# A change to a kernel

A Trainium2 kernel in raw Bass for eight cores. Each change is traced through the code before it is run; then its result is given, and at the end why.

## The inputs

From the reference program:

~~~python
kernel_name = 'mk_recurrent_d1_jaxref_1024_9c03bb'
def setup_inputs(seed: int = 0):
    np.random.seed(seed)
    _w = jnp.asarray
    def _L0_attn_setup():
        import jax, jax.numpy as jnp
        import numpy as np
        EMBED_DIM = 1024
        NUM_HEADS = 16
        HEAD_DIM = EMBED_DIM // NUM_HEADS
        BATCH = 2
        SEQ = 2048
        key = jax.random.key(seed)
        ks = jax.random.split(key, 9)
        f16 = jnp.float16
        def w(k):
            return (jax.random.normal(k, (EMBED_DIM, EMBED_DIM), dtype=jnp.float32) * 0.02).astype(f16)
        def b(k):
            return (jax.random.normal(k, (EMBED_DIM,), dtype=jnp.float32) * 0.02).astype(f16)
        hidden = (jax.random.normal(ks[0], (BATCH, SEQ, EMBED_DIM), dtype=jnp.float32) * 0.5).astype(f16)
        return {'hidden_states': hidden, 'wq': w(ks[1]), 'bq': b(ks[2]), 'wk': w(ks[3]), 'bk': b(ks[4]), 'wv': w(ks[5]), 'bv': b(ks[6]), 'wo': w(ks[7]), 'bo': b(ks[8])}
    _L0_attn_in = _L0_attn_setup()
    def _L0_ffn_setup():
        import jax, jax.numpy as jnp
        import numpy as np
        R = 64
        key = jax.random.key(seed)
        k1, k2, k3 = jax.random.split(key, 3)
        B, S, D_IN, D_OUT = (8, 4096, 1024, 1024)
        x = jax.random.normal(k1, (B, S, D_IN), dtype=jnp.float32)
        weight = jax.random.normal(k2, (D_OUT, D_IN), dtype=jnp.float32) * (1.0 / np.sqrt(D_IN))
        disha = jax.random.normal(k3, (R, D_OUT), dtype=jnp.float32) * 0.01
        return {'x': x, 'weight': weight, 'disha': disha}
    _L0_ffn_in = _L0_ffn_setup()
    _d = {
        "L0_attn_hidden_states": _L0_attn_in["hidden_states"],
        "L0_attn_wq": _L0_attn_in["wq"],
        "L0_attn_bq": _L0_attn_in["bq"],
        "L0_attn_wk": _L0_attn_in["wk"],
        "L0_attn_bk": _L0_attn_in["bk"],
        "L0_attn_wv": _L0_attn_in["wv"],
        "L0_attn_bv": _L0_attn_in["bv"],
        "L0_attn_wo": _L0_attn_in["wo"],
        "L0_attn_bo": _L0_attn_in["bo"],
        "L0_ffn_weight": _L0_ffn_in["weight"],
        "L0_ffn_disha": _L0_ffn_in["disha"],
    }
    _x0 = _d["L0_attn_hidden_states"]
    _d["L0_attn_hidden_states"] = jax.random.normal(jax.random.fold_in(jax.random.key(seed), 1), (8, 2048, 1024), dtype=_x0.dtype)
    del _x0
    return _d
~~~

## The kernel

This version passes the check below. Parts that the changes do not touch are left out, as marked.

~~~python
import numpy as np
import concourse.bass as bass
import concourse.mybir as mybir
from concourse.bass_utils import run_bass_kernel_spmd
from contextlib import ExitStack
F32 = mybir.dt.float32
F16 = mybir.dt.float16
AF = mybir.ActivationFunctionType
ALU = mybir.AluOpType
T, E, H, D = 2048, 1024, 16, 64
NP = 128
NTT = T // NP
ECH = E // NP
NTC = 4
NPAIR = H // 2
QW = 32
NPF = 8
LOG_SET = "natural_log_exp_and_others"
EXP_SET = "exp_and_others"
def fills():
    out = []
    for tc in range(NTC):
        for p in range(NPAIR):
            out += [(tc, [(p, sc, 0, 0)]) for sc in range(4 * tc + 1)]
            out.append((tc, [(p, 4 * tc + 1, NP, NP), (p, 4 * tc + 3, 3 * NP, 0)]))
            if p % 2 == 0:
                out.append((tc, [(p, 4 * tc + 2, 2 * NP, 2 * NP), (p + 1, 4 * tc + 2, 2 * NP, 0)]))
    return out
FILLS = fills()
BS = [(f, f + 1) for f in range(0, len(FILLS), 2)]
def pieces():
    out, left = [], None
    for f, (tc, units) in enumerate(FILLS):
        p = units[0][0]
        out.append((f, tc, p, [u for u in units if u[0] == p]))
        if left:
            out.append(left)
            left = None
        if units[-1][0] != p:
            left = (f, tc, p + 1, units[1:])
    return out
PIECES = pieces()
FIRST = {}
LAST = {}
FREED = {}
# ... lines 46 to 51 left out
def lowest(f):
    return min(col for _, _, _, col in FILLS[f][1])
def diagonal(f):
    tc, units = FILLS[f]
    return sorted(col // NP for _, sc, _, col in units if sc >= 4 * tc)
def kq(tc, *pairs):
    return [(k, tc, p) for p in pairs for k in "KQ"]
GSPLIT = 18
def mix(a, b):
    keyed = [((i + 0.5) / len(a), 0, x) for i, x in enumerate(a)] + [((i + 0.5) / len(b), 1, x) for i, x in enumerate(b)]
    return [x for _, _, x in sorted(keyed, key=lambda y: y[:2])]
def tile_order():
    v = {(c, h): [("V", t, h) for t in range(4 * c, 4 * c + 4)] for c in range(NTC) for h in range(2)}
    g = [("G", t, h) for t in range(NTT) for h in range(2)]
    o = [("O", t, h) for t in range(NTT) for h in range(2)]
    out = v[0, 0] + kq(0, 0)
    out += kq(0, 1, 2) + v[0, 1] + kq(0, 3, 4, 5, 6, 7) + v[1, 0] + kq(1, 0, 1)
    out += kq(1, 2) + mix(kq(1, 3) + v[1, 1] + kq(1, 4, 5, 6, 7), g[0:8]) + v[2, 0] + kq(2, 0, 1)
    out += mix(kq(2, 2, 3) + v[2, 1] + kq(2, 4, 5, 6, 7), g[8:10]) + mix(g[10:GSPLIT] + v[3, 0], []) + kq(3, 0, 1)
    out += mix(kq(3, 2, 3) + v[3, 1] + kq(3, 4), g[GSPLIT:]) + kq(3, 5, 6, 7) + o
    return out
PACE = {0: 24.0, 1: 10.4, 2: 8.0, 3: 5.5}
ADD_BY_POOL = (24, 26, 28)
EARLY = [("V", 2, 0), ("V", 3, 0)]
WINDOW = 4
LANDED = [(0.25, 4.0), (0.33, 4.3), (0.58, 7.2), (0.83, 8.2), (1.08, 9.5), (1.33, 10.9), (1.58, 11.6), (2.08, 13.0), (2.33, 13.9), (2.9, 15.7)]
WARM = 12
def chunks(t):
    return ECH + (t[0] == "O" and t[1] >= 12)
class Plan:
    def __init__(self):
# ... lines 83 to 88 left out
        self.bank = {}
        self.before = {}
# ... lines 91 to 102 left out
    def job(self, engine, token, us, rank, *after):
        self.waiting[engine].append([rank, len(self.waiting[engine]), token, us, list(after)])
    def side_work(self):
# ... lines 106 to 109 left out
        for i, token in enumerate([("X", 0), ("CST",), ("X", 1), ("WVA",), ("X", 2), ("WV", 0, 0), ("X", 3), ("WV", 0, 1), ("BV",),
                                   ("WQK", 0), ("WQK", 1), ("WQK", 2), ("WV", 1, 0), ("WV", 1, 1)]):
            job("SP", token, 0.45, i)
        for tt in range(4, NTT):
            job("SP", ("X", tt), 0.45, 13 if tt < 8 else 30, ("LNA", tt - 4))
        job("SP", ("D2",), 0.9, 16, ("K", 0, 2))
        for i in range(3, 32):
            job("SP", ("WQK", i), 0.45, 15, ("Q", (i - 3) // 8, (i - 3) % 8))
        for i in range(2 * ECH):
            job("SP", ("WL", i), 0.45, 17, *([("WEFF", i - 2)] if i >= 2 else [("Q", 0, 2)]))
        for tt in range(4, NTT):
            job("SP", ("XT", tt), 0.45, 5, ("LNA", tt))
        job("SP", ("WO",), 0.45, 6, ("G", NTT - 1, 0), ("G", NTT - 1, 1))
        job("SP", ("BO",), 0.45, 6, ("EV", "V", NTT - 1, 1))
        for tt in range(NTT):
            if tt >= 12:
                after = kq(3, *range(NPAIR)) + [(k, t, h) for k in "VG" for t in range(12, 16) for h in range(2)]
# ... lines 127 to 130 left out
            job("SP", ("XR", tt), 0.45, 20, *after)
        for m in range(2 * NTT):
            job("SP", ("STO", m), 0.45, 10, ("ADD", m))
        for tt in range(NTT):
            late = [("Q", tt // 4 - 1, 2 + tt % 4)] if tt >= 8 else []
            first = [("LNA", tt - 1)] if tt == 1 else [("LNA", tt - 2)] if tt >= 2 else []
# ... lines 137 to 149 left out
        job("DVE", ("D2H",), 0.7, 21, ("D2",))
        for i in range(2 * ECH):
            job("DVE", ("WEFF", i), 0.75, 22, ("WL", i), ("D2H",))
        for f in range(len(FILLS)):
# ... lines 154 to 188 left out
    def ready(self, after):
        t = 0.0
        for a in after:
            if a not in self.done:
                return None
            t = max(t, self.done[a])
        return t
    def pick(self, engine):
# ... lines 197 to 207 left out
        return (first, best[2]) if best else None
    def tile_needs(self, t, ec):
        kind, i, j = t
        half = ec // 4
        if kind == "V":
            return [("EVT", i, half) if i < 4 else ("XT", i), ("WVA",) if j == 0 and ec < 2 else ("WV", j, half)]
        if kind in "KQ":
            return [("EVT", x, half) if x < 4 else ("XT", x) for x in range(4 * i, 4 * i + 4)] + [("WQK", 8 * i + j)]
        if kind == "G":
            return [("EVT", i, half) if i < 4 else ("XT", i), ("WEFF", 2 * ECH - 1)]
        e = ec - (i >= 12)
        return [("WO",), ("N4", 8 * (i // 4) + e)] if e >= 0 else [("BO",)]
    def pe_choices(self):
        out = []
        now = self.free["PE"]
        def add(rank, what, on, after, slack):
            t = self.ready(after)
            if t is not None:
                out.append((max(now, t + slack), rank, what, on))
        taken = {self.bank[x] for x, _ in self.open}
        n, half = divmod(self.number.get("T", 0), 2)
        if n < 4:
            add(0, "T", (n, half), [("LNA", n), ("CST",)] + ([("EVT", n - 2, half)] if n >= 2 else []), 0.1)
        b = self.next_s
        if b < len(BS):
            after = [("EV", x, FILLS[f][0], u[0]) for f in BS[b] for u in FILLS[f][1] for x in "KQ"]
            early = 0.0
            if b:
                after += [("E", f) for f in BS[b - 1]]
                if all(a in self.done for a in after):
                    early = min(0.225, self.done[after[-1]] - self.done[after[-2]])
            add(1 if self.chunks >= self.quota[b] else 4, "S", b, after, 0.1 - early)
        n = self.next_pv
        if n < len(PIECES):
# ... lines 242 to 246 left out
            elif n == 0:
                after += [("EV",) + t for t in EARLY]
            add(2, "PV", n, after, 0.2)
        for n, ec in self.open:
            add(3, "MM", n, self.tile_needs(self.tiles[n], ec), 0.1)
        for place, n in enumerate(self.left[:WINDOW]):
            t = self.tiles[n]
# ... lines 254 to 256 left out
            for k in banks:
                if k not in taken:
# ... lines 259 to 263 left out
                    if t[0] == "G" and t[1] < 13 and t[1] > 0:
                        c = (t[1] - 1) // 4
                        after += [x for x in kq(c, *range(8))] + [(w, t[1] - 1, h) for w in "VG" for h in range(2)]
                    add(3.5 + place * 0.02 + k * 0.002, "NEW", (n, k), after, 0.1)
        return out
    def pe_run(self, start, what, on):
# ... lines 270 to 312 left out
    def walk(self):
        while True:
# ... lines 315 to 326 left out
            if engine == "PE":
                c = min((c for c in choices if c[0] <= first + 0.01), key=lambda c: c[1])
                self.pe_run(c[0], c[2], c[3])
                continue
            start, at = starts[engine]
            _, _, token, us, _ = self.waiting[engine].pop(at)
# ... lines 333 to 353 left out
def build_program():
    nc = bass.Bass("TRN2", target_bir_lowering=False)
    plan = Plan()
    TILES = plan.tiles
    x_d = nc.dram_tensor("x", [T, E], F16, kind="ExternalInput").ap()
    wqk_d = nc.dram_tensor("wqk", [NPAIR, NP, 2 * ECH * NP], F16, kind="ExternalInput").ap()
    wv_d = nc.dram_tensor("wv", [2, NP, ECH, 512], F16, kind="ExternalInput").ap()
    wo_d = nc.dram_tensor("wo", [NP, ECH, E], F16, kind="ExternalInput").ap()
    wT_d = nc.dram_tensor("wT", [E, E], F32, kind="ExternalInput").ap()
    disha_d = nc.dram_tensor("disha", [64, E], F32, kind="ExternalInput").ap()
    bv_d = nc.dram_tensor("bv", [NP, E], F16, kind="ExternalInput").ap()
    bo_d = nc.dram_tensor("bo", [NP, E], F16, kind="ExternalInput").ap()
    cst_d = nc.dram_tensor("cst", [NP, 2 * NP + 2 * ECH], F16, kind="ExternalInput").ap()
    out_d = nc.dram_tensor("out", [T, E], F32, kind="ExternalOutput").ap()
# ... lines 368 to 370 left out
    def at(name, shape, dtype, off=None):
        nonlocal used
        per = int(np.prod(shape[1:])) * mybir.dt.size(dtype)
        if off is None:
            off = used
            used += (per + 31) // 32 * 32
        assert base + off + per <= top, (name, off, per, top - base)
        return nc.alloc_sbuf_tensor_at(name, shape, dtype, offset=base + off)
    KT = at("KT", [NP, ECH, T], F16)
    V = at("V", [NP, NTT, E], F16)
    XG = at("XG", [NP, NTT + 1, ECH, NP], F16)
    o_QA = used
    QA = [at(f"QA{i}", [NP, ECH, 512], F16) for i in range(NTC - 1)]
    o_weff = used
    Weff = at("Weff", [NP, ECH, E], F16)
    wo = at("wo_sb", [NP, ECH, E], F16, o_weff)
    o_wv = used
    wv = at("wv_sb", [NP, 2, ECH, 512], F16)
    QA.append(at("QA3", [NP, ECH, 512], F16, o_wv))
    o_wqk = used
    wqk = [at(f"wqk{i}", [NP, 2, ECH, NP], F16) for i in range(3)]
    PT = at("PT", [NP, NPF, 2, 512], F16)
    xin = [at(f"xin{i}", [NP, E], F16) for i in range(4)]
# ... lines 394 to 397 left out
    R = at("R", [NP, 512], F32)
    G15 = at("G15", [NP, E], F16)
    cst = at("cst_sb", [NP, 2 * NP + 2 * ECH], F16)
    eye, bqk16 = cst[:, 0:NP], cst[:, 2 * NP:2 * NP + 2 * ECH]
    ones = at("ones", [NP, QW], F16)
    part = at("part", [NP, NP], F16)
    o_bvo = used
    bvb = at("bvb", [NP, E], F16)
    bob = at("bob", [NP, E], F16, o_bvo)
    st6 = [at(f"st6_{i}", [NP, 12], F32) for i in range(2)]
    mv = [at(f"mv_{i}", [NP, 2], F32) for i in range(2)]
    lnv = [at(f"lnv_{i}", [NP, 1], F32) for i in range(2)]
    rstd = [at(f"rstd_{i}", [NP, 1], F32) for i in range(2)]
    epsc = at("epsc", [NP, 1], F32)
    half = at("half", [NP, 1], F32)
    R16 = at("R16", [NP, 16], F32)
    bqk = at("bqk", [NP, 2 * ECH], F32)
    wbuf = [at(f"wbuf{i}", [NP, 512], F32, o_QA + 2 * 8192 + 2048 * i) for i in range(2)]
    D2 = at("D2", [NP, E], F32, o_QA + 2 * 8192 + 4096)
    xb = [at(f"xb{i}", [NP, 512], F32, o_wv + 8192 + 2048 * i) for i in range(4)]
    xb += [at(f"xb{4 + i}", [NP, 512], F32, o_wqk + 2048 * i if i < 6 else o_QA + 2048 * (i - 6)) for i in range(8)]
    def out_buffer(m):
        return xb[m % 4] if m < 24 else xb[4 + m - 24]
    def gate(tt, h):
        if tt < 13:
            return XG[:, tt, 4 * h:4 * h + 4, :].rearrange("p a b -> p (a b)")
        return (xn[0], xn[1], G15)[tt - 13][:, h * 512:(h + 1) * 512]
    def residual(tt):
        return XG[:, tt + 1, :, :].rearrange("p a b -> p (a b)") if tt >= 12 else xin[tt % 4][:]
    def keys(tc, ec):
        return XG[:, 4 * tc + 1:4 * tc + 5, ec, :]
    def nth(engine, kind):
        return {t[1:]: i + 1 for i, t in enumerate(x for x in plan.order[engine] if x[0] == kind)}
    n_ev = {k: {t[2:]: i + 1 for i, t in enumerate(x for x in plan.order["DVE"] if x[0] == "EV" and x[1] == k)} for k in "KQV"}
    n_eva = {t[1:]: i + 1 for i, t in enumerate(x for x in plan.order["ACT"] if x[0] == "EV")}
    n_gm, n_om, n_th = nth("DVE", "GM"), nth("DVE", "OM"), nth("ACT", "TH")
    n_mask, n_og = nth("POOL", "MASK"), nth("DVE", "OG")
    n_st = {t: i + 1 for i, t in enumerate(x for x in plan.order["DVE"] if x[0] in ("SA", "STAT"))}
    n_add = {m: v for e in ("DVE", "POOL") for (m,), v in nth(e, "ADD").items()}
    ends = [x[1] for x in plan.order["PE"] if x[0] == "MM" and x[2] == chunks(TILES[x[1]]) - 1]
    n_tile = {TILES[n]: i + 1 for i, n in enumerate(ends)}
    last_use = max(v for (k, i, j), v in n_tile.items() if k in "KQ" and i == 3 or k in "VG" and i >= 12)
    by_th = [t[1:] for t in plan.order["ACT"] if t[0] == "TH"]
    by_om = [t[1] for t in plan.order["DVE"] if t[0] == "OM"]
    assert [t[1:] for t in plan.order["DVE"] if t[0] == "GM"] == by_th
    assert by_om == list(range(2 * NTT))
    with ExitStack() as ctx:
        e = ctx.enter_context
        PSS = e(nc.psum_tensor("PSS", [NP, 4, 512], F32))
        PSO = e(nc.psum_tensor("PSO", [NP, 512], F32))
        PSR = e(nc.psum_tensor("PSR", [NP, 512], F32))
        PSF = e(nc.psum_tensor("PSF", [NP, 2, 512], F32))
        sem = lambda n: e(nc.semaphore(n))
        s_con, s_bv, s_bo, s_d2 = (sem(n) for n in ("s_con", "s_bv", "s_bo", "s_d2"))
        s_wv = [[sem(f"s_wv{h}{i}") for i in range(2)] for h in range(2)]
        s_wo, s_wva = sem("s_wo"), sem("s_wva")
        s_wqk = [sem(f"s_wqk{i}") for i in range(3)]
        s_wt = [sem(f"s_wt{i}") for i in range(2)]
        s_x = [sem(f"s_x{i}") for i in range(4)]
        s_xl = [sem(f"s_xl{i}") for i in range(4)]
        s_xt = [sem(f"s_xt{i}") for i in range(4)]
        s_cst, s_d2h, s_weff, s_bqk = sem("s_cst"), sem("s_d2h"), sem("s_weff"), sem("s_bqk")
        s_st, s_mv, s_ln, s_rstd, s_xn = (sem(n) for n in ("s_st", "s_mv", "s_ln", "s_rstd", "s_xn"))
        s_ve, s_rstdp = sem("s_ve"), sem("s_rstdp")
        s_t, s_evt = sem("s_t"), [sem(f"s_evt{i}") for i in range(2)]
        s_tile = sem("s_tile")
        s_ev = {k: sem(f"s_ev{k}") for k in "VKQ"}
        s_th, s_gm, s_om = sem("s_th"), sem("s_gm"), sem("s_om")
        s_s, s_exp, s_mask, s_pv = sem("s_s"), sem("s_exp"), sem("s_mask"), sem("s_pv")
        s_n1, s_n2, s_n3, s_nrm = (sem(n) for n in ("s_n1", "s_n2", "s_n3", "s_nrm"))
        s_og, s_addv, s_addp, s_eva = (sem(n) for n in ("s_og", "s_addv", "s_addp", "s_eva"))
        s_out = [sem(f"s_out{i}") for i in range(4)]
        s_outlast = sem("s_outlast")
        block = e(nc.Block())
        def ps(n):
            b = plan.bank[n]
            return PSF[:, b, :] if b < 2 else PSS[:, b - 2, :] if b < 6 else (PSO, PSR)[b - 6][:]
        psT = [PSS.ap().bitcast(F16)[:, i, 0:512] for i in range(4)]
        def tri(blocks):
            return bass.AP(cst.ap().tensor, cst.ap().offset + NP, [list(cst.ap().ap[0]), [0, 2], [0, blocks], [1, NP]])
        @block.sync
        def sync_program(sp):
            for t in plan.order["SP"]:
                if t[0] == "X":
                    tt = t[1]
                    if tt >= 4:
                        sp.wait_ge(s_xn, tt - 3)
                    sp.dma_start(out=xin[tt % 4][:], in_=x_d[tt * NP:(tt + 1) * NP, :]).then_inc(s_x[tt % 4], 16)
                elif t[0] == "CST":
                    sp.dma_start(out=cst[:], in_=cst_d).then_inc(s_con, 16)
                elif t[0] == "BV":
                    sp.dma_start(out=bvb[:], in_=bv_d).then_inc(s_bv, 16)
                elif t[0] == "WVA":
                    sp.dma_start(out=wv[:, 0, 0:2], in_=wv_d[0][:, 0:2]).then_inc(s_wva, 16)
                elif t == ("WV", 0, 0):
                    sp.dma_start(out=wv[:, 0, 2:4], in_=wv_d[0][:, 2:4]).then_inc(s_wv[0][0], 16)
                elif t[0] == "WV":
                    _, h, i = t
                    sp.dma_start(out=wv[:, h, 4 * i:4 * i + 4], in_=wv_d[h][:, 4 * i:4 * i + 4]).then_inc(s_wv[h][i], 16)
                elif t[0] == "WQK":
                    c = t[1]
                    if c >= 3:
                        sp.wait_ge(s_tile, max(n_tile[k, (c - 3) // 8, (c - 3) % 8] for k in "KQ"))
                    sp.dma_start(out=wqk[c % 3][:], in_=wqk_d[c % 8].rearrange(
                        "p (a e o) -> p a e o", a=2, e=ECH)).then_inc(s_wqk[c % 3], 16)
                elif t[0] == "D2":
                    sp.wait_ge(s_tile, n_tile["K", 0, 2])
                    sp.dma_start(out=D2[0:64, :], in_=disha_d).then_inc(s_d2, 16)
                    sp.dma_start(out=D2[64:128, :], in_=disha_d).then_inc(s_d2, 16)
                elif t[0] == "WL":
                    i, ec, h = t[1], t[1] // 2, t[1] % 2
                    if i >= 2:
                        sp.wait_ge(s_weff, i - 1)
                    else:
                        sp.wait_ge(s_tile, n_tile["Q", 0, 2])
                    sp.dma_start(out=wbuf[h][:], in_=wT_d[ec * NP:(ec + 1) * NP, h * 512:(h + 1) * 512]).then_inc(s_wt[h], 16)
                elif t[0] == "XT":
                    tt = t[1]
                    sp.wait_ge(s_xn, tt + 1)
                    sp.dma_start_transpose(out=XG[:, tt + 1, :, :], in_=xn[tt % 2][:]).then_inc(s_xt[tt % 4], 16)
                elif t[0] == "WO":
                    sp.wait_ge(s_tile, max(n_tile["G", NTT - 1, h] for h in range(2)))
                    sp.dma_start(out=wo[:], in_=wo_d).then_inc(s_wo, 16)
                elif t[0] == "BO":
                    sp.wait_ge(s_ev["V"], 2 * NTT)
                    sp.dma_start(out=bob[:], in_=bo_d).then_inc(s_bo, 16)
                elif t[0] == "XR":
                    tt = t[1]
                    if tt >= 12:
                        sp.wait_ge(s_tile, last_use)
                        sp.dma_start(out=residual(tt), in_=x_d[tt * NP:(tt + 1) * NP, :]).then_inc(s_xl[tt - 12], 16)
                        continue
                    if tt < 4:
                        sp.wait_ge(s_xn, 12 + tt + 1)
                    else:
                        sp.wait_ge(s_addv, max(n_add[2 * (tt - 4) + h] for h in range(2)))
                    sp.dma_start(out=xin[tt % 4][:], in_=x_d[tt * NP:(tt + 1) * NP, :]).then_inc(s_x[tt % 4], 16)
                elif t[0] == "STO":
                    m = t[1]
                    tt, h = m // 2, m % 2
                    if m in ADD_BY_POOL:
                        sp.wait_ge(s_addp, n_add[m])
                    else:
                        sp.wait_ge(s_addv, n_add[m])
                    sp.dma_start(out=out_d[tt * NP:(tt + 1) * NP, h * 512:(h + 1) * 512],
                                 in_=out_buffer(m)[:]).then_inc(s_out[m % 4] if m < 24 else s_outlast, 16)
            for i in range(4):
                sp.wait_ge(s_out[i], 16 * 6)
            sp.wait_ge(s_outlast, 16 * 8)
        @block.tensor
        def tensor_program(pe):
            seen = {}
            def fresh(name, v):
                if seen.get(name, 0) >= v:
                    return False
                seen[name] = v
                return True
            def bank_free(who):
                t = plan.before[who]
                if t is None:
                    return
                if t[0] == "GM":
                    if fresh("gm", n_gm[t[1:]]):
                        pe.wait_ge(s_gm, n_gm[t[1:]])
                elif t[0] == "OM":
                    if fresh("om", n_om[t[1:]]):
                        pe.wait_ge(s_om, n_om[t[1:]])
                else:
                    evicted(*t[1:])
            def evicted(kind, i, j):
                if (kind, i, j) in n_eva:
                    if fresh("eva", n_eva[kind, i, j]):
                        pe.wait_ge(s_eva, n_eva[kind, i, j])
                elif fresh("ev" + kind, n_ev[kind][i, j]):
                    pe.wait_ge(s_ev[kind], n_ev[kind][i, j])
            def tokens(tt, half):
                if tt < 4:
                    if fresh(("evt", half), tt + 1):
                        pe.wait_ge(s_evt[half], tt + 1)
                elif fresh(("xt", tt % 4), 16 * (tt // 4)):
                    pe.wait_ge(s_xt[tt % 4], 16 * (tt // 4))
            pe.wait_ge(s_cst, 2)
            wide = part.ap()
            wide = bass.AP(wide.tensor, wide.offset, [list(wide.ap[0]), [0, 4], [1, NP]])
            psW = PSR[:].rearrange("p (a b) -> p a b", a=4)
            for i in range(WARM):
                pe.matmul(psW, part[:], wide, start=True, stop=True)
            pe.wait_ge(s_con, 16)
            for t in plan.order["PE"]:
                if t[0] == "W":
                    for i in range(t[1]):
                        pe.matmul(psW, part[:], wide, start=True, stop=True)
                elif t[0] == "T":
                    _, tt, half = t
                    if half == 0:
                        pe.wait_ge(s_xn, tt + 1)
                    if tt >= 2:
                        tokens(tt - 2, half)
                    for j in range(4 * half, 4 * half + 4):
                        ins = pe.transpose(psT[2 * (tt % 2) + half][:, j % 4 * NP:(j % 4 + 1) * NP], xn[tt % 2][:, j * NP:(j + 1) * NP], eye)
                    ins.then_inc(s_t, 1)
                elif t[0] == "MM":
                    _, n, ec = t
                    kind, i, j = TILES[n]
                    if ec == 0:
                        bank_free(n)
                        if 2 <= plan.bank[n] < 6 and fresh("exp", len(FILLS)):
                            pe.wait_ge(s_exp, len(FILLS))
                        if kind in "KQ":
                            c = 8 * i + j
                            if fresh(("wqk", c % 3), 16 * (c // 3 + 1)):
                                pe.wait_ge(s_wqk[c % 3], 16 * (c // 3 + 1))
                        if kind == "G" and fresh("weff", 2 * ECH):
                            pe.wait_ge(s_weff, 2 * ECH)
                    e = ec - (i >= 12)
                    if kind == "O" and e < 0 and fresh("bo", 16):
                        pe.wait_ge(s_bo, 16)
                    if kind == "O" and e >= 0 and fresh("wo", 16):
                        pe.wait_ge(s_wo, 16)
                    if ec % 4 == 0 and kind in "VG":
                        tokens(i, ec // 4)
                    if ec % 4 == 0 and kind in "KQ":
                        for tt in range(4 * i, 4 * i + 4):
                            tokens(tt, ec // 4)
                    if kind == "V" and j == 0 and ec == 0 and fresh("wva", 16):
                        pe.wait_ge(s_wva, 16)
                    if kind == "V" and ec == (2 if j == 0 and ec < 4 else ec // 4 * 4) and fresh(("wv", j, ec // 4), 16):
                        pe.wait_ge(s_wv[j][ec // 4], 16)
                    if kind == "O" and e >= 0 and fresh("nrm", 8 * (i // 4) + e + 1):
                        pe.wait_ge(s_nrm, 8 * (i // 4) + e + 1)
                    if kind == "V":
                        l, r = XG[:, i + 1, ec, :], wv[:, j, ec, :]
                    elif kind == "K":
                        l, r = wqk[(8 * i + j) % 3][:, 0, ec, :], keys(i, ec)
                    elif kind == "Q":
                        l, r = wqk[(8 * i + j) % 3][:, 1, ec, :], keys(i, ec)
                    elif kind == "G":
                        l, r = XG[:, i + 1, ec, :], Weff[:, ec, j * 512:(j + 1) * 512]
                    elif e < 0:
                        l, r = part[:], bob[:, j * 512:(j + 1) * 512]
                    else:
                        l, r = QA[i // 4][:, e, i % 4 * NP:(i % 4 + 1) * NP], wo[:, e, j * 512:(j + 1) * 512]
                    for q in range(4):
                        ins = pe.matmul(ps(n)[QW * q:QW * q + QW, :], l[:, QW * q:QW * q + QW], r, start=ec == 0, stop=ec == chunks(TILES[n]) - 1)
                    if ec == chunks(TILES[n]) - 1:
                        ins.then_inc(s_tile, 1)
                elif t[0] == "S":
                    for i, f in enumerate(BS[t[1]]):
                        tc, units = FILLS[f]
                        for u in units:
                            evicted("K", tc, u[0])
                            evicted("Q", tc, u[0])
                        if f >= 2 and fresh("exp", f - 1):
                            pe.wait_ge(s_exp, f - 1)
                        for p, sc, off, col in units:
                            for h in range(2):
                                ins = pe.matmul(PSS[:, 2 * i + h, col:col + 512 - off],
                                                KT[64 * h:64 * h + 64, p, sc * NP:(sc + 1) * NP],
                                                QA[tc][64 * h:64 * h + 64, p, off:512], start=True, stop=True)
                        ins.then_inc(s_s, 1)
                elif t[0] == "PV":
                    f, tc, p, units = PIECES[t[1]]
                    k = 8 * tc + p
                    head, tail = t[1] == FIRST[tc, p], t[1] == LAST[tc, p]
                    if t[1] == 0:
                        for tile in EARLY:
                            evicted(*tile)
                    if head and k > 0 and fresh("nrm", k):
                        pe.wait_ge(s_nrm, k)
                    if diagonal(f):
                        if fresh("mask", n_mask[f,]):
                            pe.wait_ge(s_mask, n_mask[f,])
                    elif fresh("exp", f + 1):
                        pe.wait_ge(s_exp, f + 1)
                    for _, sc, off, col in units:
                        evicted("V", sc, p // 4)
                        for q in range(4):
                            c = p * NP + D * (q % 2) + QW * (q // 2)
                            pe.matmul(PSO[QW * q:QW * q + QW, off:512], V[:, sc, c:c + QW],
                                      PT[:, f % NPF, q % 2, col:col + 512 - off], start=head, stop=tail and sc == units[-1][1])
                    for _, sc, off, col in units:
                        for q in range(4):
                            tiles = [t for t in ((0, 3), (1, 2))[q // 2] if t >= off // NP]
                            if tiles:
                                a = PT[:, f % NPF, q % 2, :].rearrange("p (t c) -> p t c", c=NP)
                                lo, hi = (t + (col - off) // NP for t in (tiles[0], tiles[-1]))
                                ins = pe.matmul(PSR[QW * q:QW * q + QW, 256 - NP * len(tiles):256], ones[:],
                                                a[:, lo:hi + 1:max(1, hi - lo), :], start=head,
                                                stop=tail and (sc == units[-1][1] or len(tiles) == 2))
                    ins.then_inc(s_pv, 1)
        @block.vector
        def vector_program(dve):
            for t in plan.order["DVE"]:
# ... lines 691 to 707 left out
                elif t[0] == "LNA":
# ... lines 709 to 713 left out
                    if tt >= 2:
                        if tt - 2 < 4:
                            dve.wait_ge(s_t, 2 * (tt - 1))
                        else:
                            dve.wait_ge(s_xt[(tt - 2) % 4], 16 * ((tt - 2) // 4))
                    dve.tensor_scalar(xn[tt % 2][:], xin[tt % 4][:], mv[tt % 2][:, 0:1], rstd[tt % 2][:],
                                      ALU.subtract, ALU.mult).then_inc(s_xn, 1)
                elif t[0] == "BQ":
                    dve.wait_ge(s_con, 16)
                    dve.tensor_copy(bqk[:], bqk16).then_inc(s_bqk, 1)
                elif t[0] == "D2H":
                    dve.wait_ge(s_d2, 32)
                    dve.tensor_scalar(D2[:], D2[:], 0.5, None, ALU.mult).then_inc(s_d2h, 1)
                elif t[0] == "WEFF":
                    i, ec, h = t[1], t[1] // 2, t[1] % 2
                    c = slice(h * 512, (h + 1) * 512)
                    if i == 0:
                        dve.wait_ge(s_d2h, 1)
                    dve.wait_ge(s_wt[h], 16 * (ec + 1))
                    dve.scalar_tensor_tensor(Weff[:, ec, c], wbuf[h][:], 0.5, D2[:, c], ALU.mult, ALU.add).then_inc(s_weff, 1)
                elif t[0] == "EV":
                    _, kind, i, j = t
                    n = TILES.index((kind, i, j))
                    if kind == "V" and i + j == 0:
                        dve.wait_ge(s_bv, 16)
                    dve.wait_ge(s_tile, n_tile[TILES[n]])
                    if kind == "V":
                        c = slice(j * 512, (j + 1) * 512)
                        dve.tensor_tensor(V[:, i, c], ps(n), bvb[:, c], ALU.add).then_inc(s_ev["V"], 1)
                    elif kind == "K":
                        dve.tensor_scalar(KT[:, j, i * 512:(i + 1) * 512], ps(n), bqk[:, j:j + 1], None,
                                          ALU.add).then_inc(s_ev["K"], 1)
                    else:
                        if i == 2 and j == 0:
                            dve.wait_ge(s_weff, 2 * ECH)
                        dve.tensor_scalar(QA[i][:, j, :], ps(n), bqk[:, 8 + j:9 + j], None, ALU.add).then_inc(s_ev["Q"], 1)
                elif t[0] == "GM":
                    _, tt, h = t
                    n = TILES.index(("G", tt, h))
                    dve.wait_ge(s_th, n_th[tt, h])
                    if tt in (13, 14):
                        dve.wait_ge(s_xt[(tt + 1) % 4 if tt == 13 else 3], 48)
                    dve.scalar_tensor_tensor(gate(tt, h), th[by_th.index((tt, h)) % 2][:], 1.0, ps(n),
                                             ALU.add, ALU.mult).then_inc(s_gm, 1)
                elif t[0] == "OM":
                    m = t[1]
                    tt, h = m // 2, m % 2
                    n = TILES.index(("O", tt, h))
                    dve.wait_ge(s_tile, n_tile["O", tt, h])
                    if 4 <= m < 24:
                        dve.wait_ge(s_out[m % 4], 16 * (m // 4))
                    if m >= 30:
                        dve.wait_ge(s_tile, n_tile["O", 3, 1])
                    if m < 24:
                        if m == 0:
                            dve.wait_ge(s_bo, 16)
                        dve.tensor_tensor(out_buffer(m)[:], ps(n), bob[:, h * 512:(h + 1) * 512], ALU.add).then_inc(s_om, 1)
                    else:
                        dve.tensor_tensor(out_buffer(m)[:], ps(n), gate(tt, h), ALU.mult).then_inc(s_om, 1)
                elif t[0] == "OG":
                    m = t[1]
                    dve.wait_ge(s_om, n_om[m,])
                    dve.wait_ge(s_gm, n_gm[m // 2, m % 2])
                    dve.tensor_tensor(out_buffer(m)[:], out_buffer(m)[:], gate(m // 2, m % 2), ALU.mult).then_inc(s_og, 1)
                elif t[0] == "ADD":
                    m = t[1]
                    tt, h = m // 2, m % 2
                    if m < 24:
                        dve.wait_ge(s_og, n_og[m,])
                    else:
                        dve.wait_ge(s_om, n_om[m,])
                    if tt < 12:
                        dve.wait_ge(s_x[tt % 4], 16 * (tt // 4 + 5))
                    else:
                        dve.wait_ge(s_xl[tt - 12], 16)
                    dve.tensor_tensor(out_buffer(m)[:], out_buffer(m)[:], residual(tt)[:, h * 512:(h + 1) * 512], ALU.add).then_inc(s_addv, 1)
                elif t[0] == "N1":
                    k = t[1]
                    dve.wait_ge(s_pv, LAST[k // 8, k % 8] + 1)
                    if k > 0:
                        dve.wait_ge(s_n2, k)
                    dve.transpose(T1[:], PSR[:, 0:256]).then_inc(s_n1, 1)
                elif t[0] == "N2":
                    k = t[1]
                    some = T1[:].rearrange("p (a j c) -> p a j c", a=2, c=QW)[:, :, :, 0]
                    outer, inner = R16[:].rearrange("p (a j) -> p a j", j=4)[:, 0:4:3, :], R16[:].rearrange("p (a j) -> p a j", j=4)[:, 1:3, :]
                    dve.wait_ge(s_n1, k + 1)
                    if k > 0:
                        dve.wait_ge(s_n3, k)
                    dve.reciprocal(outer[0:64], some[0:64])
                    dve.reciprocal(inner[64:128], some[64:128])
                    dve.reciprocal(outer[64:128], some[0:64])
                    dve.reciprocal(inner[0:64], some[64:128]).then_inc(s_n2, 1)
                elif t[0] == "N3":
                    k = t[1]
                    dve.wait_ge(s_n2, k + 1)
                    if k > 0:
                        dve.wait_ge(s_nrm, k)
                    wide = R16.ap()
                    wide = bass.AP(wide.tensor, wide.offset, [list(wide.ap[0]), [1, 16], [0, QW]])
                    dve.transpose(R[:].rearrange("p (j c) -> p j c", c=QW), wide).then_inc(s_n3, 1)
                elif t[0] == "N4":
                    k = t[1]
                    dve.wait_ge(s_n3, k + 1)
                    dve.tensor_tensor(QA[k // 8][:, k % 8, :], PSO[:], R[:], ALU.mult).then_inc(s_nrm, 1)
        @block.scalar
        def scalar_program(act):
            act.preload_act_table_set(LOG_SET)
            act.wait_ge(s_cst, 1)
            for t in plan.order["ACT"]:
                if t[0] == "LNR":
                    tt = t[1]
                    act.wait_ge(s_mv, tt + 1)
                    if tt >= 2:
                        act.wait_ge(s_xn, tt - 1)
                    act.activation(lnv[tt % 2][:], mv[tt % 2][:, 1:2], AF.Ln, bias=epsc[:]).then_inc(s_ln, 1)
                    act.wait_ge(s_ln, tt + 1)
                    act.activation(rstd[tt % 2][:], lnv[tt % 2][:], AF.Exp, scale=-0.5).then_inc(s_rstd, 1)
                elif t[0] == "SET":
                    act.preload_act_table_set(EXP_SET)
                elif t[0] == "EVT":
                    tt = t[1]
                    act.wait_ge(s_t, 2 * tt + 1)
                    act.activation(XG[:, tt + 1, 0:4, :].rearrange("p a b -> p (a b)"), psT[2 * (tt % 2)], AF.Copy).then_inc(s_evt[0], 1)
                elif t[0] == "E":
                    f = t[1]
                    c = slice(lowest(f), 512)
                    act.wait_ge(s_s, f + 1)
                    if f >= NPF:
                        act.wait_ge(s_pv, FREED[f - NPF] + 1)
                    act.activation(PT[:, f % NPF, :, c], PSS[:, f % 2 * 2:f % 2 * 2 + 2, c], AF.Exp, bias=-2.0, scale=0.125).then_inc(s_exp, 1)
                elif t[0] == "EV":
                    _, kind, i, j = t
                    n = TILES.index((kind, i, j))
                    if n_eva[kind, i, j] == 1:
                        act.wait_ge(s_bqk, 1)
                    act.wait_ge(s_tile, n_tile[TILES[n]])
                    o = KT[:, j, 0:512] if kind == "K" else QA[0][:, j, :]
                    b = j if kind == "K" else 8 + j
                    act.activation(o, ps(n), AF.Identity, bias=bqk[:, b:b + 1]).then_inc(s_eva, 1)
                elif t[0] == "TH":
                    _, tt, h = t
                    n = TILES.index(("G", tt, h))
                    i = by_th.index((tt, h))
                    act.wait_ge(s_tile, n_tile["G", tt, h])
                    if i >= 2:
                        act.wait_ge(s_gm, i - 1)
                    act.activation(th[i % 2][:], ps(n), AF.Tanh).then_inc(s_th, 1)
        @block.gpsimd
        def gpsimd_program(pool):
            pool.memset(epsc[:], 1e-5).then_inc(s_cst, 1)
            pool.memset(half[:], -0.5)
            pool.memset(part[:], 1.0 / NP)
            pool.memset(ones[:], 1.0).then_inc(s_cst, 1)
            pool.wait_ge(s_cst, 2)
            pool.wait_ge(s_con, 16)
            for t in plan.order["POOL"]:
                if t[0] == "RSTD":
                    tt = t[1]
                    pool.wait_ge(s_mv, tt + 1)
                    pool.wait_ge(s_xn, tt - 1)
                    pool.tensor_tensor(lnv[tt % 2][:], mv[tt % 2][:, 1:2], epsc[:], ALU.add).then_inc(s_ve, 1)
                    pool.wait_ge(s_ve, tt - 3)
                    pool.tensor_tensor(rstd[tt % 2][:], lnv[tt % 2][:], half[:], ALU.pow).then_inc(s_rstdp, 1)
                elif t[0] == "MASK":
                    f = t[1]
# ... lines 880 to 882 left out
                    a = a[:, :, blocks[0]:blocks[-1] + 1:max(1, blocks[-1] - blocks[0]), :]
                    pool.tensor_tensor(a, a, tri(len(blocks)), ALU.mult).then_inc(s_mask, 1)
                elif t[0] == "ADD":
                    m = t[1]
                    tt, h = m // 2, m % 2
                    pool.wait_ge(s_om, n_om[m,])
                    pool.wait_ge(s_xl[tt - 12], 16)
                    pool.tensor_tensor(out_buffer(m)[:], out_buffer(m)[:], residual(tt)[:, h * 512:(h + 1) * 512],
                                       ALU.add).then_inc(s_addp, 1)
    return nc
def make_inputs(inputs):
# ... lines 894 to 897 left out
    wv = np.asarray(inputs["L0_attn_wv"])
    wo = np.asarray(inputs["L0_attn_wo"])
    bq = np.asarray(inputs["L0_attn_bq"])
    bk = np.asarray(inputs["L0_attn_bk"])
# ... lines 902 to 905 left out
    def by_pair(a):
        return a.reshape(NPAIR, NP, ECH, NP).transpose(0, 3, 2, 1)
    def by_row(a):
        return np.ascontiguousarray(a.reshape(E, ECH, NP).transpose(2, 1, 0))
    rows = np.arange(NP).reshape(2, 2, QW).transpose(1, 0, 2).reshape(NP)
    common = dict(
        wqk=np.ascontiguousarray(np.stack([by_pair(wk), by_pair(wq)], axis=2)).reshape(NPAIR, NP, 2 * ECH * NP),
        wv=np.ascontiguousarray(by_row(wv).reshape(NP, ECH, 2, 512).transpose(2, 0, 1, 3)), wo=np.ascontiguousarray(by_row(wo)[rows]),
        wT=np.ascontiguousarray(w.T.astype(np.float32)),
        disha=np.ascontiguousarray(disha.astype(np.float32)),
        bv=np.ascontiguousarray(np.broadcast_to(bv.reshape(1, E), (NP, E))),
        bo=np.ascontiguousarray(np.broadcast_to(bo.reshape(1, E), (NP, E))),
        cst=np.ascontiguousarray(np.concatenate([np.eye(NP, dtype=f16), np.triu(np.ones((NP, NP), dtype=f16)),
                                                 bk.reshape(ECH, NP).T, bq.reshape(ECH, NP).T], axis=1)),
    )
    return [dict(x=np.ascontiguousarray(x[b]), **common) for b in range(8)]
def kernel(**inputs):
    in_maps = make_inputs(inputs)
    nc = build_program()
    res = run_bass_kernel_spmd(nc, in_maps, core_ids=list(range(8)))
    return np.stack([res.results[b]["out"] for b in range(8)], axis=0)
~~~

## The check

Each version is built for the chip and then run in the instruction-level simulator with its race detector on. The run must end, and the outputs must be finite and agree with the reference within bounds. A version can fail by a data race, a semaphore race, a deadlock, NaN or inf, wrong values, a read of memory that it has not written, or a refusal by the build. The simulator fills memory that was never written with NaN and refuses most reads of bytes that still belong to an earlier tile. The race detector takes semaphore waits and drains, with what follows from them, as order. Queue order serves between TensorE's matmuls and transposes, except in the row-tile case below; on another engine it does not order a compute instruction's write after an earlier compute instruction's read, whatever the distance. It also counts as data races, when nothing orders them, two engines on one PSUM bank and 32-partition quadrant, reads included; two matmuls from different row tiles of one tiling mode into one bank and quadrant; and two Pool instructions in which different Q7 cores both read or both write the same 16 partitions, the cores being counted from each operand's start partition. A wait on an engine's compute instruction covers its earlier compute instructions. Most reads of SBUF or PSUM bytes last written under another tensor's name are refused, padding included.

## Change 1, to the kernel above

~~~diff
--- before.py
+++ after.py
@@ -468,6 +468,7 @@
         s_og, s_addv, s_addp, s_eva = (sem(n) for n in ("s_og", "s_addv", "s_addp", "s_eva"))
         s_out = [sem(f"s_out{i}") for i in range(4)]
         s_outlast = sem("s_outlast")
+        s_half, s_omh, s_addh = sem("s_half"), sem("s_omh"), sem("s_addh")
         block = e(nc.Block())
         def ps(n):
             b = plan.bank[n]
@@ -537,13 +538,18 @@
                     tt, h = m // 2, m % 2
                     if m in ADD_BY_POOL:
                         sp.wait_ge(s_addp, n_add[m])
+                    elif m < 31:
+                        sp.wait_ge(s_addv, n_add[m])
                     else:
-                        sp.wait_ge(s_addv, n_add[m])
+                        for c, s, v in ((0, s_addh, 1), (256, s_addv, n_add[m])):
+                            sp.wait_ge(s, v)
+                            sp.dma_start(out=out_d[tt * NP:(tt + 1) * NP, 512 + c:768 + c], in_=out_buffer(m)[:, c:c + 256]).then_inc(s_outlast, 16)
+                        continue
                     sp.dma_start(out=out_d[tt * NP:(tt + 1) * NP, h * 512:(h + 1) * 512],
                                  in_=out_buffer(m)[:]).then_inc(s_out[m % 4] if m < 24 else s_outlast, 16)
             for i in range(4):
                 sp.wait_ge(s_out[i], 16 * 6)
-            sp.wait_ge(s_outlast, 16 * 8)
+            sp.wait_ge(s_outlast, 16 * 9)
         @block.tensor
         def tensor_program(pe):
             seen = {}
@@ -609,6 +615,20 @@
                                 pe.wait_ge(s_wqk[c % 3], 16 * (c // 3 + 1))
                         if kind == "G" and fresh("weff", 2 * ECH):
                             pe.wait_ge(s_weff, 2 * ECH)
+                    if (kind, i, j) == ("O", NTT - 1, 1):
+                        if fresh("nrm", 32):
+                            pe.wait_ge(s_nrm, 32)
+                        for step in (2 * ec, 2 * ec + 1):
+                            half, e = divmod(step, ECH + 1)
+                            w = slice(512 + 256 * half, 768 + 256 * half)
+                            l, r = (QA[3][:, e - 1, 3 * NP:], wo[:, e - 1, w]) if e else (part[:], bob[:, w])
+                            for q in range(4):
+                                ins = pe.matmul((PSR if half else ps(n))[QW * q:QW * q + QW, 0:256], l[:, QW * q:QW * q + QW], r, start=e == 0, stop=e == ECH)
+                            if step == ECH:
+                                ins.then_inc(s_half, 1)
+                            elif step == 2 * ECH + 1:
+                                ins.then_inc(s_tile, 1)
+                        continue
                     e = ec - (i >= 12)
                     if kind == "O" and e < 0 and fresh("bo", 16):
                         pe.wait_ge(s_bo, 16)
@@ -759,6 +779,15 @@
                     m = t[1]
                     tt, h = m // 2, m % 2
                     n = TILES.index(("O", tt, h))
+                    if m == 31:
+                        dve.wait_ge(s_half, 1)
+                        dve.tensor_tensor(out_buffer(m)[:, 0:256], ps(n)[:, 0:256], gate(tt, h)[:, 0:256], ALU.mult).then_inc(s_omh, 1)
+                        dve.wait_ge(s_xl[tt - 12], 16)
+                        dve.wait_ge(s_omh, 1)
+                        dve.tensor_tensor(out_buffer(m)[:, 0:256], out_buffer(m)[:, 0:256], residual(tt)[:, 512:768], ALU.add).then_inc(s_addh, 1)
+                        dve.wait_ge(s_tile, n_tile["O", tt, h])
+                        dve.tensor_tensor(out_buffer(m)[:, 256:512], PSR[:, 0:256], gate(tt, h)[:, 256:512], ALU.mult).then_inc(s_om, 1)
+                        continue
                     dve.wait_ge(s_tile, n_tile["O", tt, h])
                     if 4 <= m < 24:
                         dve.wait_ge(s_out[m % 4], 16 * (m // 4))
@@ -786,7 +815,9 @@
                         dve.wait_ge(s_x[tt % 4], 16 * (tt // 4 + 5))
                     else:
                         dve.wait_ge(s_xl[tt - 12], 16)
-                    dve.tensor_tensor(out_buffer(m)[:], out_buffer(m)[:], residual(tt)[:, h * 512:(h + 1) * 512], ALU.add).then_inc(s_addv, 1)
+                    c = slice(256 if m == 31 else 0, 512)
+                    dve.tensor_tensor(out_buffer(m)[:, c], out_buffer(m)[:, c], residual(tt)[:, h * 512 + c.start:(h + 1) * 512],
+                                      ALU.add).then_inc(s_addv, 1)
                 elif t[0] == "N1":
                     k = t[1]
                     dve.wait_ge(s_pv, LAST[k // 8, k % 8] + 1)
~~~

### Trace

1. Hunks in order.
 - Semaphores: `s_half, s_omh, s_addh` are added.
 - `sync_program`, STO: m = 31 becomes two DMAs of 256 columns, gated by `s_addh` and `s_addv`. Both increment `s_outlast`, and the final wait goes from 128 to 144.
 - `tensor_program`: tile ("O", 15, 1) is computed as two 256-column halves, the first into `ps(n)`, the second into `PSR`, after `s_nrm` 32. `s_half` and `s_tile` are incremented.
 - `vector_program`, OM 31: multiply and add on columns 0:256, then multiply on 256:512 from `PSR`.
 - `vector_program`, ADD: a slice `c`, equal to 256:512 for m = 31 and 0:512 otherwise.

2. Loop arithmetic on TensorE. `chunks(("O", 15, 1))` is 8 + 1 = 9, so ec runs 0..8 and the steps run 0..17.
 - First trip, ec = 0: step 0 gives half 0, e = 0, `part` by `bob[:, 512:768]`, `start=True`. Step 1 gives e = 1, `QA[3][:, 0, 384:512]` by `wo[:, 0, 512:768]`.
 - Middle trip, ec = 4: step 8 gives half 0, e = 8, `stop=True`, then `s_half`. Step 9 gives half 1, e = 0, `bob[:, 768:1024]`, `start=True` in `PSR`.
 - Last trip, ec = 8: steps 16 and 17 give e = 7 and 8, and step 17 increments `s_tile` once.
 - The old tile used `QA[3][:, e, 3*NP:4*NP]` and `wo[:, e, 512:1024]`. The two halves give the same sums. `part` is 1/128 and `bob` is the bias repeated in 128 rows, so e = 0 adds the bias.

3. Does the second half's `start=True` harm the first half? By the Trainium skill's PSUM page, a first matmul clears the written-bits of its own 2 KiB bank in the quadrants it writes. Half 0 has finished at step 8, and half 1 is meant for another bank. This depends on `ps(n)` not being `PSR`. Bank 7 would be needed for that.

4. Can ("O", 15, 1) own bank 6 or 7? The bank list in `pe_choices` is left out. The printed MM branch waits for all `E` only when `2 <= plan.bank[n] < 6`; its `bank_free` handles only GM, OM and EV. In `bank_free`, an O tile in `PSO` or `PSR` would have no printed wait for the attention reader of that bank. The two `EARLY` V tiles, evicted before PV 0, explain why `ps` knows banks 6 and 7. The printed lines therefore point to O tiles using 0..5 only, which leaves `PSR` to attention by then; the bank list itself is not visible.

5. Is `PSR` free when step 9 writes it? Its last reader is N1 for k = 31, `dve.transpose(T1[:], PSR[:, 0:256])`. N2 waits `s_n1` 32, N3 waits `s_n2` 32, N4 waits `s_n3` 32 and raises `s_nrm` to 32. The new `pe.wait_ge(s_nrm, 32)`, or an earlier wait recorded in `seen`, precedes step 0. That chain orders the read before the write, and no PV piece can remain, since N1 31 waits for `LAST`.

6. Could the new wait on `s_nrm` 32 stall TensorE ahead of work that N4 31 needs? O tiles 12..15 have eight members. With six banks, two of them must be closed before the last one can open, as the windowed choice prefers earlier tiles. Closing ("O", 12, x) takes its e = 7 chunk, whose own wait is `s_nrm` 32. That wait already sits earlier in the PE stream, with every PV before it, so no cycle follows.

7. The `continue` skips the waits on `s_bo` and `s_wo`. ("O", 12, 0), opened earlier, waits for `s_bo` at e = -1, and the first O chunk of all waits for `s_wo`. Both waits stand earlier on the same in-order stream and cover the new reads of `bob` and `wo`. The `bank_free` and `exp` waits stand above the inserted block and still run at ec = 0.

8. DVE first half: `dve.wait_ge(s_half, 1)`, then a read of `ps(n)[:, 0:256]` while TensorE writes `PSR`. A same-bank collision would need TensorE still in `ps(n)`, but it left that bank at step 8. One input is PSUM and one SBUF, with an fp32 SBUF output: legal. `gate(15, 1)` is the second half of `G15`, so `[:, 0:256]` is its columns 512:768.

9. Is the gate ordered before this earlier read? The GM write precedes N4 31 on DVE if G tiles finish ahead of the last K/Q pairs, as `tile_order` places them. TensorE has waited on `s_nrm` 32, then `s_half` follows. The same chain held through `s_tile`, so moving the wait to `s_half` keeps it.

10. The dropped wait `s_tile >= n_tile["O", 3, 1]` protected `out_buffer(31)`, which is `xb[11]` at `o_QA + 2048`, bytes of `QA[0]`. `assert by_om == list(range(2 * NTT))` puts OM 30, which still makes that wait, before OM 31 on DVE. `s_half` also covers the earlier matmuls. WAR is ordered.

11. First add: `s_xl[3] >= 16` orders the residual, and `s_omh` 1 orders the read after the multiply. Could the new `s_xl` wait block DVE for ever? XR 15 needs `last_use`, which counts only K, Q, V and G tiles. SP being in order, a STO ahead of XR 15 that waits for a later ADD would be trouble. XR 15 becomes ready before the O tail and the plan fills idle SP slots, so that placement is not indicated; the `pick` details are left out.

12. Second half: `s_tile` for the tile, then `PSR[:, 0:256]` into columns 256:512, raising `s_om` to 32. ADD 31 waits `s_om` 32 and `s_xl`, then uses `c` = 256:512 and residual 768:1024. For other m, `c.start` is 0, so the operands are unchanged. 31 is not in `ADD_BY_POOL`, so `s_addv` serves it.

13. Stores: `s_addh` 1 gates buffer columns 0:256 to out columns 512:768, and `s_addv` gates 256:512 to 768:1024. The first DMA reads while DVE writes the other 256 columns: disjoint bytes. `s_outlast` receives seven increments for m = 24..30 and two for 31, 9 × 16 = 144, equal to the final wait.

14. Names: `half` and `e` were already local in `tensor_program`; `part`, `bob` and `xb[11]` are written under their own names before being read. Three more semaphores stay below the 256 on the core, of which some are reserved.

15. No fault follows from the printed lines. The riskiest access is the write into `PSR`; `pe.wait_ge(s_nrm, 32)` orders it after N1. What remains open is the hidden bank choice for O tiles and the SP placement. The forecast is that the version will pass.

Verdict before the run: it passes the check (chance of passing: 86 in 100).

### Result

The version passed the check. It also gave the right result on a Trainium2 chip.

## Why change 1 passed

A near version failed with a data race:

~~~text
PsumBankConflict: PSUM bank conflict (core 0): DVE READ(PSF) and the earlier PE WRITE(PSF) both use PSUM bank 6, partitions 0-31, and nothing orders them: the earlier instruction is PE instruction #8370 and engine DVE is only synchronized with PE instructions through #8341.
Prior Instruction I-9338 :  PE Matmult out=[dt.float32@PSF_set+256:[[1024, 32], [1, 256]]] in=[dt.float16@wo_sb_50_set+6912:[[8192, 128], [1, 256]], dt.float16@QA3_52_set+3456:[[4096, 128], [1, 32]]] start_tensor_calc=False stop_tensor_calc=False tile_size=(128, 32) tile_position=(0, 0) 
[cut]
~~~

From that version to this one:

~~~diff
--- before.py
+++ after.py
@@ -621,9 +621,8 @@
                         for step in (2 * ec, 2 * ec + 1):
                             half, e = divmod(step, ECH + 1)
-                            c = slice(256 * half, 256 * half + 256)
                             w = slice(512 + 256 * half, 768 + 256 * half)
                             l, r = (QA[3][:, e - 1, 3 * NP:], wo[:, e - 1, w]) if e else (part[:], bob[:, w])
                             for q in range(4):
-                                ins = pe.matmul(ps(n)[QW * q:QW * q + QW, c], l[:, QW * q:QW * q + QW], r, start=e == 0, stop=e == ECH)
+                                ins = pe.matmul((PSR if half else ps(n))[QW * q:QW * q + QW, 0:256], l[:, QW * q:QW * q + QW], r, start=e == 0, stop=e == ECH)
                             if step == ECH:
                                 ins.then_inc(s_half, 1)
@@ -788,5 +787,5 @@
                         dve.tensor_tensor(out_buffer(m)[:, 0:256], out_buffer(m)[:, 0:256], residual(tt)[:, 512:768], ALU.add).then_inc(s_addh, 1)
                         dve.wait_ge(s_tile, n_tile["O", tt, h])
-                        dve.tensor_tensor(out_buffer(m)[:, 256:512], ps(n)[:, 256:512], gate(tt, h)[:, 256:512], ALU.mult).then_inc(s_om, 1)
+                        dve.tensor_tensor(out_buffer(m)[:, 256:512], PSR[:, 0:256], gate(tt, h)[:, 256:512], ALU.mult).then_inc(s_om, 1)
                         continue
                     dve.wait_ge(s_tile, n_tile["O", tt, h])
~~~

The place where it could most easily have broken is the moment DVE reads the first half of tile ("O", 15, 1) while TensorE is still producing the second. DVE waits only `dve.wait_ge(s_half, 1)`, raised at step 8, and then reads `ps(n)[:, 0:256]`; steps 9 to 17 are unordered with that read.

The line that keeps it right is `pe.matmul((PSR if half else ps(n))[QW * q:QW * q + QW, 0:256], ...)`: the second half goes to another bank. The near version wrote it to columns `c` of `ps(n)`. Its message shows this pair's write: `PSF_set+256`, 256 columns, `wo_sb_50_set+6912`, which is e - 1 = 6 at column 768, so step 16, against a DVE read of the same PSF bank on partitions 0-31. Disjoint columns did not help. The PSUM page states the deciding rule: two engines may not use one bank and quadrant at once, whatever the address.

`PSR` is free because N1 for k = 31 reads it last, and N2, N3 and N4 chain to `s_nrm` 32, which `pe.wait_ge(s_nrm, 32)` or an earlier wait recorded by `fresh` meets before step 9. DVE reads `PSR` only after the tile's `s_tile`, raised at step 17.

The trace in hindsight. Steps 5 and 8 decided it: `PSR` is released through `s_nrm` 32, and DVE reads `ps(n)` while TensorE writes another bank. Recounted: 9 chunks, 18 steps, `s_half` at step 8, `s_tile` at step 17, nine stores giving 144. Step 4 inferred from printed waits that O tiles avoid banks 6 and 7, the bank list being left out; the near message places this tile in PSF. Step 6's tile order and step 11's position of XR 15 rested on left-out planning lines; the run ended and passed, which settles both for this build. Step 9 leaned on the order of GM and N4 in the plan, also unprinted; the pass leaves no race there in the simulator.

To carry over. When a PSUM tile is split so that VectorE can drain one part while TensorE fills the other, check that the parts lie in different banks or different 32-partition quadrants (disjoint columns are not enough) and that a borrowed bank's last reader is waited for.
